# A change to a kernel

A Trainium2 kernel in raw Bass. Each change is traced through the code before it is run; then its result is given, and at the end why.

## The inputs

The reference program's inputs, by name, type and shape:

~~~text
x: float32 [3125, 256]
src: int32 [50000]
dst: int32 [50000]
edge_attr_64: float32 [50000, 64]
edge_weight: float32 [50000]
edge_weight_n2: float32 [50000]
L0_gnn_gamma: float32 [256]
L0_gnn_beta: float32 [256]
L0_gnn_W_in: float32 [256, 256]
L0_gnn_b_in: float32 [256]
L0_gnn_W_out: float32 [256, 256]
L0_gnn_b_out: float32 [256]
L0_gnn_W_x2i: float32 [512, 512]
L0_gnn_b_x2i: float32 [512]
L0_gnn_W_h2h: float32 [256, 512]
L1_gnn_Wl: float32 [3, 256, 256]
L1_gnn_bl: float32 [3, 256]
L1_gnn_Wr: float32 [3, 256, 256]
L1_gnn_We: float32 [3, 256, 64]
L1_gnn_be: float32 [3, 256]
L2_gnn_W_pre: float32 [256, 256]
L2_gnn_b_pre: float32 [256]
L2_gnn_W1: float32 [256, 256]
L2_gnn_b1: float32 [256]
L2_gnn_W2: float32 [256, 256]
L2_gnn_b2: float32 [256]
L2_gnn_W_post: float32 [256, 256]
L2_gnn_b_post: float32 [256]
L3_gnn_W: float32 [256, 256]
L3_gnn_b: float32 [256]
L3_gnn_gamma: float32 [256]
L3_gnn_beta: float32 [256]
~~~

## The kernel

This version passes the check below. Parts that the changes do not touch are left out, as marked.

~~~python
import math
from contextlib import ExitStack
import concourse.bass as bass
from concourse import mybir
F32 = mybir.dt.float32
F16 = mybir.dt.float16
BF16 = mybir.dt.bfloat16
I32 = mybir.dt.int32
U32 = mybir.dt.uint32
ALU = mybir.AluOpType
ACT = mybir.ActivationFunctionType
AX = mybir.AxisListType
P = 125
EPS = 1e-5
WIDE = 4
EC = 8
PIECES = 5
EXACT = 2048
def places(events):
    return {e: n + 1 for n, e in enumerate(events)}
def build_gnn(nc, x, src, dst, edge_attr, edge_w, edge_w2, gamma0, beta0, W_in, b_in, W_out, b_out, W_x2i, b_x2i,
              W_h2h, Wl, bl, Wr, We, be, W_pre, b_pre, W1, b1, W2, b2, W_post, b_post, W3, b3, gamma3, beta3, out):
    N, D = x.shape
    NT = N // P
    E, EA = edge_attr.shape
    EM = E // 128
    TAIL = E - EM * 128
    ET = EM + 1
    CH = -(-ET // EC)
    in_chunk = lambda c: min(EC, ET - EC * c)
    COLS = WIDE * P
    LAYERS = Wl.shape[0]
    RANGES = [(r * WIDE, min(WIDE, NT - r * WIDE)) for r in range(-(-NT // WIDE))]
    NR = len(RANGES)
    ROWS = NT // PIECES
    K0 = 120
    ZERO, REPEAT = 1000, 6
    SLAB = 128 * ZERO * REPEAT
    DUMP = N * N + 2 * N
    CELLS = -(-3 * (DUMP + 512) // SLAB) * SLAB // 3
    cell_mat = nc.dram_tensor("cell_mat", [CELLS, 3], F32, kind="Internal").ap()
    count_mat = nc.dram_tensor("count_mat", [N, N], F16, kind="Internal").ap()
    cell_rows = nc.dram_tensor("cell_rows", [EC * CH, 128], F32, kind="Internal").ap()
    h_d = nc.dram_tensor("h_d", [N, D], F32, kind="Internal").ap()
    hT_d = nc.dram_tensor("hT_d", [2, 128, N], F32, kind="Internal").ap()
    deg_d = nc.dram_tensor("deg_d", [1, N], F32, kind="Internal").ap()
    LAG_C = 6
    LAG = EC * LAG_C
    VALS = 6
    AHEAD = EC + 4
    PEAK_LOADS = 13
    PEAK_TILES = EM // PEAK_LOADS
    PEAK_SLOT, SCALE_SLOT = 37, 38
    IN_STEPS = [(r, t) for r in range(NR) for t in range(NT)]
    NS = len(IN_STEPS)
    GROUPS = [(r, g) for r in range(NR) for g in range(NR)]
    STEPS = [(p, r) for p in range(1, 7) for r in range(NR)]
    LAST_OF = {s: m for m, s in enumerate(STEPS)}
    EPI = [(p, r) for p in range(7) for r in range(NR)]
    OUTS = {0: ["O"], 1: ["O"], 2: ["O"], 3: ["O", "O2"], 4: ["O"], 5: ["O", "O2"], 6: []}
    TRS = {0: [], 1: ["T"], 2: ["T"], 3: ["T", "T2"], 4: [], 5: ["T2"], 6: []}
    TR_AT = places(["w%d" % i for i in range(3 * LAYERS)] + [("feat", t) for t in range(NT)]
# ... lines 63 to 65 left out
    OUT_AT = places(["mean", "var"] + [("feat", t) for t in range(NT)]
                    + [(p, r, s, k) for p, r in EPI for s in OUTS[p] for k in range(RANGES[r][1])])
    NORM = [(p, r) for p, r in EPI if p in (0, 3, 5)]
    GATE_AT = places([(p, r, k) for p, r in NORM for k in range(RANGES[r][1])])
    NORM_AT = places(NORM + [("F", t) for t in range(NT)])
    NAT_AT = places([("feat", t) for t in range(NT)]
                    + [(p, r, k) for p, r in EPI if 1 <= p <= 5 for k in range(RANGES[r][1])])
    AGR_AT = places([(p, r) for p, r in EPI if p >= 4])
    with ExitStack() as ctx:
        def sb(name, shape, dt=F32):
            return ctx.enter_context(nc.sbuf_tensor(name, shape, dt))
        def sem(name):
            return ctx.enter_context(nc.semaphore(name))
        psum = ctx.enter_context(nc.psum_tensor("psum", [128, 8, 512], F32))
        FR = sb("FR", [128, 2 * NT * D])
        AR = sb("AR", [128, 2 * NT * D])
        Q = sb("Q", [128, 11000])
        SA = sb("SA", [128, N])
        ROW = sb("ROW", [128, N])
# ... lines 85 to 94 left out
        nat = lambda a: a.rearrange("p (t f) -> p t f", t=NT)
        Xn = nat(Q[0:P, 0:NT * D])
        Bn = [nat(AR[0:P, i * NT * D:(i + 1) * NT * D]) for i in range(2)]
        feat = [FR[0:P, b * NT * D:(b + 1) * NT * D].bitcast(F16).rearrange("p (t c f) -> p t c f", t=NT, c=2) for b in range(2)]
        ring = FR[:, 0:PIECES * ROWS * COLS // 2]
        parts = FR[0:P, PIECES * ROWS * COLS // 2:PIECES * ROWS * COLS // 2 + NT * D].bitcast(F16).rearrange("p (c t f) -> p c t f", c=2, t=NT)
        ain = AR[:, 0:2 * N].rearrange("p (h n) -> p h n", h=2)
        aout = AR[:, 2 * N:4 * N].rearrange("p (h n) -> p h n", h=2)
        outT = AR[:, NT * D:NT * D + 2 * N].rearrange("p (h n) -> p h n", h=2)
        cells = [Q[0:P, s * 3 * COLS:(s + 1) * 3 * COLS] for s in range(3)]
        q0 = 9 * COLS
        split = [Q[0:P, q0 + s * 2 * COLS:q0 + (s + 1) * 2 * COLS].bitcast(F16).rearrange("p (c q n) -> p c q n", c=2, q=2) for s in range(3)]
        q1 = q0 + 6 * COLS
        counts = [Q[0:P, q1 + s * COLS // 2:q1 + (s + 1) * COLS // 2].bitcast(F16) for s in range(4)]
        q2 = q1 + 2 * COLS
        outw = Q[0:P, q2:q2 + 4 * COLS].bitcast(F16).rearrange("p (k c n) -> p k c n", k=WIDE, c=2)
        XW = NT * D
        h_now = [Q[0:P, XW + s * WIDE * D:XW + (s + 1) * WIDE * D].rearrange("p (k f) -> p k f", k=WIDE) for s in range(2)]
        xo = XW + 2 * WIDE * D
        hT_now = [Q[:, xo + s * 2 * COLS:xo + (s + 1) * 2 * COLS].rearrange("p (h n) -> p h n", h=2) for s in range(2)]
        agg = Q[:, XW:XW + 4 * COLS].rearrange("p (a h n) -> p a h n", a=2, h=2)
        xT = Q[:, XW + 4 * COLS:XW + 6 * COLS].rearrange("p (h n) -> p h n", h=2)
        has_edge = Q[0:96, XW + 6 * COLS:XW + 6 * COLS + (N + 1) // 2].bitcast(BF16)[:, 0:N]
        deg_all = AR[0:96, 0:N]
        w3 = lambda t_, a, k, n: t_[:, a:a + k * n].rearrange("p (k n) -> p k n", k=k)
# ... lines 120 to 134 left out
        def tiny(n, parts_=P):
            so[0] += n
            return small[0:parts_, so[0] - n:so[0]]
        mv_s = [tiny(2 * WIDE).rearrange("p (k c) -> p k c", c=2) for _ in range(2)]
        bn6 = tiny(6 * WIDE).rearrange("p (k c) -> p k c", c=6)
# ... lines 140 to 158 left out
        ROOM = 2.0 ** -max(0, math.ceil(math.log2(2 * E / 65504)))
# ... lines 160 to 162 left out
        std3, scale3, shift3 = gate[:, 0, 4:6], gate[:, 0, 6:8], gate[:, 0, 8:10]
        deg_stage = [gate[0:1, s, 0:COLS] for s in range(2)]
        ones_wide = xT[0:P, 0, 0:128]
        wE_s = gate[:, 0, 256:512]
        acc = lambda m: psum[:, 2 * (m % 2):2 * (m % 2) + 2, 0:COLS]
        trp = psum[:, 4:6, 0:512]
        outp = lambda n: psum[0:P, 6 + n % 2, :]
        ro = [0]
        def carve(n, parts_=128):
            ro[0] += n
            return ROW[0:parts_, ro[0] - n:ro[0]]
        ETP = EC * CH
        cell_f, cell_neg, cell_less, dump, dst_c, free = (carve(ETP) for _ in range(6))
        vals = [carve(3 * EC).rearrange("p (k c) -> p k c", c=3) for _ in range(VALS)]
        at = [carve(EC).bitcast(U32) for _ in range(VALS)]
# ... lines 178 to 181 left out
        own = carve(1)
        zero_block = SA[:, 0:ZERO]
        weights = SA[:, ZERO:ZERO + 5 * ETP].bitcast(BF16).rearrange("p (t c) -> p t c", c=10)
        hT = lambda t: Q[:, XW + (t % 4) * 2 * P:XW + (t % 4 + 1) * 2 * P].rearrange("p (h n) -> p h n", h=2)
        qo = XW + 8 * P
        GAP = NT + 1
        iota16 = Q[:, qo:qo + P * GAP // 2].bitcast(F16).rearrange("p (a b) -> p a b", b=GAP)[:, :, 0:NT]
        qe = qo + P * GAP // 2
        src_i, dst_i = (Q[:, qe + i * ETP:qe + (i + 1) * ETP].bitcast(I32) for i in range(2))
        w_e1, w_e2, src_f = (Q[:, qe + i * ETP:qe + (i + 1) * ETP] for i in range(2, 5))
        iota_f = FR[:, 0:N]
        upper_f = FR[:, 3200:3328]
# ... lines 194 to 201 left out
        before = [Q[:, qe + s * EC * 64:qe + (s + 1) * EC * 64].bitcast(BF16).rearrange("p (k n) -> p k n", k=EC) for s in range(2)]
        OH = NT * (P + 1) // 2
# ... lines 204 to 215 left out
        d_before = lambda t: ded(t // EC)[:, 80 + t % EC:81 + t % EC]
        in_acc = psum[:, 0:2, 0:COLS]
        out_acc = psum[:, 2:4, 0:COLS]
        deg_acc = psum[:, 4, 0:COLS]
        turn = [psum[0:P, 5 + s, :].bitcast(F16).rearrange("p (k c n) -> p k c n", k=WIDE, c=2)[:, :, :, 0:P] for s in range(2)]
        def slot(m, j):
            w = RANGES[STEPS[m][1]][1] * P
            return ring[0:P, j * ROWS * COLS // 2:(j + 1) * ROWS * COLS // 2].bitcast(F16)[:, 0:ROWS * w].rearrange("p (t n) -> p t n", t=ROWS)
        def wide_slot(n, w):
            return ring[0:P, (n % 4) * 3 * COLS:(n % 4) * 3 * COLS + 3 * w]
        names = ("rows_clear norm_in bias_in zeros zeroed edges_in x_in w_in raw_in masks mask_step iota_ready prep cell_ready cells_turned cells_out "
                 "ones_ready stat bias_ready tr_done tr_read out_done out_read nat_ready w_step ocol be_done be_ready "
                 "hT_kept h_kept feat_hi feat_split peak_ready scale0_ready peak_a_ready scale_a_ready peak_read "
                 "abs_done eq_done before_done claim_done free_ready w_ready sum_done ded_read vals_ready attr_hi attr_lo onehot_ready attr_done s_ready "
                 "hi_ready lo_ready count_ready step_done turned in_read deg_read out_mm out_added deg_staged "
                 "gates gate_used mv_ready std_ready norm_ready agr_ready agg_ready piece_used "
                 "link_s flag_ready scale_ready wE_ready max_ready split_hi split_lo w2_in deg_in row_in row_root row_ready "
                 "deg_nat_in root_ready dinv_ready edge_flags wide_deg outT_ready fin_ready last_scales y_stored").split()
        S = {n: sem(n) for n in names}
# ... lines 235 to 238 left out
        landed = [sem(f"landed{s}") for s in range(2)]
        cells_in = [sem(f"cells_in{s}") for s in range(3)]
        count_stored = [sem(f"count_stored{s}") for s in range(4)]
        load_in = [sem(f"load_in{s}") for s in range(PIECES)]
        wide_in = [sem(f"wide_in{s}") for s in range(4)]
        deg_kept = [sem(f"deg_kept{s}") for s in range(2)]
        kept_by = lambda s, sweeps: 16 * sweeps * len(range(s, NR, 2))
        epi_in = [sem(f"epi_in{s}") for s in range(2)]
        in_landed = {0: 16 * ((ET + 1) // 2), 1: 16 * (ET // 2)}
        cell_v = cell_mat[0:N * N, :].rearrange("(t p d) c -> p t (d c)", p=P, d=N)
        count_v = count_mat.rearrange("(t p) d -> p t d", p=P)
        wv = lambda w: w.rearrange("(k p) n -> p k n", p=128)
        attr_main = edge_attr[0:EM * 128, :].rearrange("(p t) a -> p t a", p=128)
        by_node = lambda m: m.rearrange("(t p) f -> p t f", p=P)
        def run_schedule(eng, piece, stage, finish=None, begin=None, end=None, degrees=None):
            def steps(wide):
                before_ = None
                for m, (p, r) in enumerate(STEPS):
                    if r == 0 and begin:
# ... lines 258 to 286 left out
        SRC = {1: Xn, 2: Bn[0], 3: Bn[1], 4: Bn[0], 5: Bn[1], 6: Bn[0]}
        block = ctx.enter_context(nc.Block())
        @block.sync
        def _(sp):
            for a, b in ((src_i, src), (dst_i, dst), (w_e1, edge_w), (w_e2, edge_w2)):
                sp.dma_start(a[:, 0:EM], b[0:EM * 128].rearrange("(p t) -> p t", p=128)).then_inc(S["edges_in"], 16)
                sp.dma_start(a[0:TAIL, EM:ET], b[EM * 128:E].rearrange("(p t) -> p t", p=TAIL), allow_slow_non_contiguous=True).then_inc(S["edges_in"], 16)
            sp.wait_ge(S["zeros"], 1)
            flat = cell_mat.rearrange("a b -> (a b)")
            for j in range(3 * CELLS // SLAB):
                sp.dma_start(flat[j * SLAB:(j + 1) * SLAB].rearrange("(p k a) -> p k a", p=128, k=REPEAT),
                             zero_block.unsqueeze(1).to_broadcast([128, REPEAT, ZERO])).then_inc(S["zeroed"], 16)
            sp.wait_ge(S["feat_split"], 2 * PIECES)
            for i in range(PEAK_LOADS):
                if i >= 2:
                    sp.wait_ge(S["peak_read"], i - 1)
                sp.dma_start(peak_buf[i % 2].rearrange("p (t a) -> p t a", a=EA), attr_main[:, i * PEAK_TILES:(i + 1) * PEAK_TILES, :]).then_inc(peak_in[i % 2], 16)
            sp.wait_ge(S["peak_read"], PEAK_LOADS - 1)
            sp.dma_start(peak_buf[PEAK_LOADS % 2][0:TAIL, 0:EA], edge_attr[EM * 128:E, :]).then_inc(peak_in[PEAK_LOADS % 2], 16)
            for lo, hi in ((0, K0), (K0, P)):
                sp.dma_start(by_node(h_d)[lo:hi], Xn[lo:hi]).then_inc(S["h_kept"], 16)
            sp.wait_ge(S["h_kept"], 32)
            for c in range(CH):
# ... lines 310 to 313 left out
                n = min(EC, EM - EC * c)
                sp.dma_start(attr32[c % 2][:, 0:n], attr_main[:, EC * c:EC * c + n, :]).then_inc(attr_in[c % 2], 16)
                if n < EC:
                    sp.dma_start(attr32[c % 2][0:TAIL, n], edge_attr[EM * 128:E, :]).then_inc(attr_in[c % 2], 16)
            for s in range(2):
                sp.wait_ge(landed[s], in_landed[s])
            sp.wait_ge(S["s_ready"], 2)
            def load_cells(n):
                r, t = IN_STEPS[n]
                c0, w = RANGES[r][0] * P, RANGES[r][1] * P
                for lo, hi in ((0, K0), (K0, P)):
                    sp.dma_start(cells[n % 3][lo:hi, 0:3 * w], cell_v[lo:hi, t, 3 * c0:3 * (c0 + w)]).then_inc(cells_in[n % 3], 16)
            for n in range(3):
                load_cells(n)
            for n, (r, t) in enumerate(IN_STEPS):
                c0, w = RANGES[r][0] * P, RANGES[r][1] * P
                sp.wait_ge(S["count_ready"], n + 1)
                for lo, hi in ((0, K0), (K0, P)):
                    sp.dma_start(count_v[lo:hi, t, c0:c0 + w], counts[n % 4][lo:hi, 0:w]).then_inc(count_stored[n % 4], 16)
                if n + 3 < NS:
                    sp.wait_ge(S["lo_ready"], n + 1)
# ... lines 335 to 339 left out
            def load_epilogue(r):
                t0, nt = RANGES[r]
                for lo, hi in ((0, K0), (K0, P)):
                    sp.dma_start(Xn[lo:hi, t0:t0 + nt], by_node(x)[lo:hi, t0:t0 + nt]).then_inc(epi_in[r % 2], 16)
                    sp.dma_start(h_now[r % 2][lo:hi, 0:nt], by_node(h_d)[lo:hi, t0:t0 + nt]).then_inc(epi_in[r % 2], 16)
                sp.dma_start(hT_now[r % 2][:, :, 0:nt * P], hT_d[:, :, t0 * P:(t0 + nt) * P].rearrange("h p n -> p h n")).then_inc(epi_in[r % 2], 16)
            for s in range(4):
# ... lines 347 to 353 left out
            q0_, qw = RANGES[-1][0] * P, RANGES[-1][1] * P
            sp.dma_start(deg_d[:, q0_:q0_ + qw], deg_stage[(NR - 1) % 2][:, 0:qw]).then_inc(deg_kept[(NR - 1) % 2], 16)
            def load_counts(m, j):
                r = STEPS[m][1]
                c0, w = RANGES[r][0] * P, RANGES[r][1] * P
                for lo, hi in ((0, K0), (K0, P)):
                    sp.dma_start(slot(m, j)[lo:hi], count_v[lo:hi, j * ROWS:(j + 1) * ROWS, c0:c0 + w]).then_inc(load_in[j], 16)
            def load_wide(n):
                r, t = IN_STEPS[n % NS]
                c0, w = RANGES[r][0] * P, RANGES[r][1] * P
                for lo, hi in ((0, K0), (K0, P)):
                    sp.dma_start(wide_slot(n, w)[lo:hi], cell_v[lo:hi, t, 3 * c0:3 * (c0 + w)]).then_inc(wide_in[n % 4], 16)
            for r in range(2, NR):
                sp.wait_ge(S["mv_ready"], NORM_AT[0, r - 2])
                load_epilogue(r)
            sp.wait_ge(S["out_done"], OUT_AT[0, NR - 1, "O", RANGES[-1][1] - 1])
            for a, wt in ((w_pre, W_pre), (w_1, W1), (w_2, W2), (w_post, W_post), (w_3, W3)):
                sp.dma_start(a, wv(wt)).then_inc(S["w2_in"], 16)
            for s in range(2):
                sp.wait_ge(deg_kept[s], kept_by(s, 1))
            def begin(p, wide):
                if p == 1:
                    if wide:
                        for s in range(2):
                            sp.wait_ge(deg_kept[s], kept_by(s, 2))
                    sp.dma_start(deg_all, deg_d.to_broadcast([96, N])).then_inc(S["deg_in"], 16)
                    sp.dma_start(deg_nat, deg_d.rearrange("a (t p) -> p (a t)", p=P), allow_slow_non_contiguous=True).then_inc(S["deg_nat_in"], 16)
                if p == 4:
                    sp.wait_ge(S["agg_ready"], LAST_OF[3, NR - 1] + 1)
                    sp.dma_start(ROW[:, :], deg_d.to_broadcast([128, N])).then_inc(S["row_in"], 16)
            def piece(m, j, wide):
                if wide:
                    for i_ in range(ROWS):
                        n = NS + m * NT + j * ROWS + i_
                        sp.wait_ge(S["piece_used"], n - 3)
                        load_wide(n)
                    return
                if m:
                    sp.wait_ge(S["piece_used"], (m - 1) * PIECES + j + 1)
                load_counts(m, j)
            def degrees():
                for n in range(NS):
                    if n >= 4:
                        sp.wait_ge(S["piece_used"], n - 3)
                    load_wide(n)
                    r, t = IN_STEPS[n]
                    if t == NT - 1:
                        q0_, qw = RANGES[r][0] * P, RANGES[r][1] * P
                        sp.wait_ge(S["deg_staged"], NR + r + 1)
                        sp.dma_start(deg_d[:, q0_:q0_ + qw], deg_stage[r % 2][:, 0:qw]).then_inc(deg_kept[r % 2], 16)
            def end(wide):
                for t in range(NT):
                    sp.wait_ge(S["norm_ready"], NORM_AT["F", t])
                    sp.dma_start(out[t * P:(t + 1) * P, :], Xn[:, t]).then_inc(S["y_stored"], 16)
                sp.wait_ge(S["y_stored"], 16 * NT)
            run_schedule(sp, piece, lambda *_: None, begin=begin, end=end, degrees=degrees)
        @block.gpsimd
        def _(pool):
            pool.memset(ident[:, :], 0.0).then_inc(S["mask_step"], 1)
            pool.memset(upper_f, 1.0).then_inc(S["mask_step"], 1)
            pool.iota(own, pattern=[[0, 1]], base=0, channel_multiplier=1, allow_small_or_imprecise_dtypes=True).then_inc(S["masks"], 1)
            pool.wait_ge(S["mask_step"], 2)
            pool.affine_select(out=ident[:, :], in_=ident[:, :], compare_op=ALU.not_equal, fill=1.0,
                               base=0, pattern=[[-1, 128]], channel_multiplier=1).then_inc(S["masks"], 1)
            pool.affine_select(out=upper_f, in_=upper_f, compare_op=ALU.is_gt, fill=0.0,
                               base=0, pattern=[[1, 128]], channel_multiplier=-1).then_inc(S["masks"], 1)
            pool.wait_ge(S["masks"], 3)
            pool.tensor_copy(upper, upper_f).then_inc(S["masks"], 1)
            pool.tensor_copy(ident16[:, :], ident[:, :]).then_inc(S["masks"], 1)
            pool.iota(iota_f, pattern=[[1, N]], base=-(N // 2), channel_multiplier=0, allow_small_or_imprecise_dtypes=True).then_inc(S["iota_ready"], 1)
            pool.wait_ge(S["iota_ready"], 1)
            pool.tensor_copy(iota16, iota_f.rearrange("p (a b) -> p a b", b=NT)).then_inc(S["iota_ready"], 1)
            pool.dma_start(gamma_b, gamma0.unsqueeze(0).to_broadcast([P, D])).then_inc(S["norm_in"], 16)
            pool.dma_start(beta_b, beta0.unsqueeze(0).to_broadcast([P, D])).then_inc(S["norm_in"], 16)
            for i_, v in enumerate((b_pre, b1, b2, b3, gamma3, beta3, be[0], be[1], be[2])):
                pool.dma_start(cols[:, i_, :], v.rearrange("(h p) -> p h", p=128), allow_slow_non_contiguous=True).then_inc(S["ocol"], 16)
            r1 = lambda v: v.unsqueeze(0)
            pool.wait_ge(S["ones_ready"], 2)
            for q in (0, 32, 64):
                row = lambda b: brow[q + b:q + b + 1, 0:D]
                for a, v in ((row(0), b_in), (brow[q:q + 1, D:2 * D], b_out), (brow[q + 1:q + 2, :], b_x2i),
                             (row(2), bl[0]), (row(3), bl[1]), (row(4), bl[2]), (row(5), b_post)):
                    pool.dma_start(a, r1(v)).then_inc(S["bias_in"], 16)
            pool.wait_ge(S["zeroed"], 16 * (3 * CELLS // SLAB))
            for t in range(ET):
                c, k = divmod(t, EC)
                if k == 0:
                    pool.wait_ge(S["vals_ready"], c + 1)
                if t >= 2:
                    pool.wait_ge(landed[t % 2], 16 * (t // 2))
                pool.indirect_dma_start(out=cell_mat, out_offset=bass.IndirectOffsetOnAxis(ap=at[c % VALS][:, k:k + 1], axis=0),
                                        in_=vals[c % VALS][:, k], in_offset=None, compute_op=ALU.add).then_inc(landed[t % 2], 16)
            for n, (r, t) in enumerate(IN_STEPS):
                w = RANGES[r][1] * P
                pool.wait_ge(cells_in[n % 3], 32 * (n // 3 + 1))
                if n >= 4:
                    pool.wait_ge(count_stored[n % 4], 32 * (n // 4))
                    pool.wait_ge(S["step_done"], n - 3)
                pool.tensor_copy(counts[n % 4][:, 0:w], cells[n % 3][:, 0:3 * w].rearrange("p (n c) -> p n c", c=3)[:, :, 0]).then_inc(S["count_ready"], 1)
        @block.scalar
        def _(act):
            for lo, hi in ((0, K0), (K0, P)):
                act.dma_start(Xn[lo:hi], by_node(x)[lo:hi]).then_inc(S["x_in"], 16)
            for l in range(LAYERS):
                act.dma_start(raw_l[:, l], wv(Wl[l])).then_inc(S["raw_in"], 16)
# ... lines 459 to 479 left out
            def keep(t):
                act.wait_ge(S["tr_read"], TR_AT["feat", t])
                act.dma_start(hT_d[:, :, t * P:(t + 1) * P].rearrange("h p n -> p h n"), hT(t)).then_inc(hT_out[t % 4], 16)
# ... lines 483 to 501 left out
            def load_rows(c):
                if c >= 2:
                    act.wait_ge(S["abs_done"], EC * (c - 1))
                a, b = max(EC * c - 1, 0), min(EC * c + EC + 1, ET)
                i_ = a - (EC * c - 1)
                act.dma_start(rows[c % 2][:, i_:i_ + b - a], cell_rows[a:b, :].unsqueeze(0).to_broadcast([128, b - a, 128])).then_inc(rows_in[c % 2], 16)
            for c in range(2):
                load_rows(c)
            def distance(t):
                c, k = divmod(t, EC)
                if k == 0:
                    act.wait_ge(rows_in[c % 2], 16 * (c // 2 + 1))
                if t >= 2:
                    act.wait_ge(S["eq_done"], t - 1)
                act.activation(apart[t % 2].rearrange("p (j n) -> p j n", j=3), rows[c % 2][:, k:k + 3], ACT.Abs,
                               bias=cell_neg[:, t:t + 1]).then_inc(S["abs_done"], 1)
                if k == 1 and 0 <= c + 1 < CH and c:
                    load_rows(c + 1)
            def equal(t):
                c, k = divmod(t, EC)
                act.wait_ge(S["abs_done"], t + 1)
                act.activation(same[c % 3][:, k], apart[t % 2].rearrange("p (j n) -> p j n", j=3), ACT.Relu, bias=1.0, scale=-1.0).then_inc(S["eq_done"], 1)
            def step_equal(t):
                if t + 1 < ET:
                    distance(t + 1)
                if t < ET:
                    equal(t)
            def attr_hi(c):
                act.wait_ge(attr_in[c % 2], 16 * (c // 2 + 1) + (16 if c == CH - 1 else 0))
                if c >= 2:
                    act.wait_ge(S["attr_done"], EC * (c - 1))
                if c == 0:
                    act.wait_ge(S["scale_a_ready"], 1)
                n = in_chunk(c)
                act.activation(attr16[c % 2][:, 0:n, 0], attr32[c % 2][:, 0:n], ACT.Copy, scale=scale_a).then_inc(S["attr_hi"], 1)
            def sums_out(c):
                n = in_chunk(c)
                act.wait_ge(S["sum_done"], EC * c + n)
                if c >= 2:
                    act.wait_ge(S["vals_ready"], c - 1)
                act.activation(ded_s[c % 2], ded(c)[:, 0:88], ACT.Copy).then_inc(S["ded_read"], 1)
# ... lines 543 to 558 left out
            act.wait_ge(S["attr_done"], ET)
            act.activation(SA[:, 0:4 * COLS].rearrange("p (b n) -> p b n", b=4), psum[:, 0:4, 0:COLS], ACT.Copy, scale=unscale_a).then_inc(S["s_ready"], 1)
            def turned(n):
                r, t = IN_STEPS[n]
                nt, tt = RANGES[r][1], t % WIDE
                act.wait_ge(S["step_done"], n + 1)
                if tt == 0 and n:
                    act.wait_ge(S["out_mm"], r * NR + t // WIDE)
                act.activation(outw[:, 0:nt, :, tt * P:(tt + 1) * P], turn[n % 2][:, 0:nt], ACT.Copy).then_inc(S["turned"], 1)
                if t == NT - 1:
                    c0, w = RANGES[r][0] * P, nt * P
                    act.activation(ain[:, :, c0:c0 + w], in_acc[:, :, 0:w], ACT.Copy, scale=unscale0).then_inc(S["in_read"], 1)
            for n, (r, t) in enumerate(IN_STEPS):
                w = RANGES[r][1] * P
                act.wait_ge(cells_in[n % 3], 32 * (n // 3 + 1))
                if n >= 3:
                    act.wait_ge(S["step_done"], n - 2)
# ... lines 576 to 594 left out
            def deviations(p, r):
                nt = RANGES[r][1]
                act.wait_ge(S["mv_ready"], NORM_AT[p, r])
                act.activation(std_s[r % 2][:, 0:nt], mv_s[r % 2][:, 0:nt, 1], ACT.Sqrt, bias=eps[0:P, :]).then_inc(S["std_ready"], 1)
# ... lines 599 to 603 left out
            def evac_T(p, r, s, to):
                w = RANGES[r][1] * P
                act.wait_ge(S["tr_done"], TR_AT[p, r, s])
                act.activation(to[:, :, 0:w], trp[:, :, 0:w], ACT.Copy).then_inc(S["tr_read"], 1)
# ... lines 608 to 682 left out
                def normalise(r):
                    t0, nt = RANGES[r]
                    act.wait_ge(S["last_scales"], r + 1)
                    for k in range(nt):
                        act.activation(Xn[:, t0 + k], Xn[:, t0 + k], ACT.Identity, bias=last_shift[r % 2][:, k:k + 1],
                                       scale=last_rstd[r % 2][:, k:k + 1]).then_inc(S["norm_ready"], 1)
# ... lines 689 to 696 left out
        def _(pe):
# ... lines 698 to 760 left out
            def claim(t):
                if t == 0:
                    pe.wait_ge(S["eq_done"], 1)
                    pe.wait_ge(S["be_ready"], 1)
                    pe.matmul(d_claim(0), same[0][:, 0, 1], weights[:, 0, 1:2], start=True, stop=True, skip_group_check=True).then_inc(S["claim_done"], 1)
                    return
                u = t - 1
                pe.wait_ge(S["w_ready"], t)
                pe.matmul(d_claim(t), same[u // EC % 3][:, u % EC, 2], w_now[u % 4][:, 0:1], start=True, stop=True, skip_group_check=True).then_inc(S["claim_done"], 1)
# ... lines 770 to 783 left out
            def attributes(t):
                c, k = divmod(t, EC)
                if k == 0:
                    pe.wait_ge(S["attr_lo"], c + 1)
                pe.wait_ge(S["onehot_ready"], t + 1)
                own_attr = attr16[c % 2][:, k].rearrange("p c a -> p (c a)")
                for a, (t0, nt) in zip(attr_acc, RANGES):
                    last = pe.matmul(a, own_attr, onehot[t % 3][:, t0:t0 + nt], start=t == 0, stop=t == ET - 1, skip_group_check=True)
                last.then_inc(S["attr_done"], 1)
# ... lines 793 to 835 left out
            def turns(n):
                r, t = IN_STEPS[n]
                if n >= 2:
                    pe.wait_ge(S["turned"], n - 1)
                for k in range(RANGES[r][1]):
                    for c in range(2):
                        last = pe.transpose(turn[n % 2][:, k, c], split[n % 3][:, c, 1, k * P:(k + 1) * P], ident16[0:P, 0:P])
                return last
# ... lines 844 to 868 left out
            def wait_out(n):
                if n - 2 in readers:
                    s_, v_ = readers[n - 2]
                    pe.wait_ge(S[s_], v_)
# ... lines 873 to 896 left out
            def piece(m, j, wide):
# ... lines 898 to 916 left out
                for i_ in range(ROWS):
                    t = j * ROWS + i_
                    if wide:
                        n = NS + m * NT + t
                        pe.wait_ge(wide_in[n % 4], 32 * (n // 4 + 1))
                        for hh in range(2):
                            f = slice(hh * 128, (hh + 1) * 128)
# ... lines 924 to 948 left out
            def transposes(p, r, s, from_):
                t0, nt = RANGES[r]
                pe.wait_ge(S["tr_read"], TR_AT[p, r, s] - 1)
                for hh in range(2):
                    for k in range(nt):
                        last = pe.transpose(trp[:, hh, k * P:(k + 1) * P], from_[:, t0 + k, hh * 128:(hh + 1) * 128], ident[0:P, 0:P])
                last.then_inc(S["tr_done"], 1)
# ... lines 956 to 986 left out
            def begin(p, wide):
                if p == 1:
                    return
                if p == 2:
                    pe.wait_ge(S["tr_read"], TR_AT["W_pre"] - 1)
# ... lines 992 to 1010 left out
            def degrees():
                pe.wait_ge(S["wide_deg"], 1)
                pe.wait_ge(S["deg_read"], NR)
                for n, (r, t) in enumerate(IN_STEPS):
                    w = RANGES[r][1] * P
                    pe.wait_ge(wide_in[n % 4], 32 * (n // 4 + 1))
                    if t == 0 and r:
                        pe.wait_ge(S["deg_read"], NR + r)
                    pe.matmul(deg_acc[:, 0:w], ones_wide, wide_slot(n, w).rearrange("p (n c) -> p n c", c=3)[:, :, 0],
                              start=t == 0, stop=t == NT - 1, skip_group_check=True).then_inc(S["piece_used"], 1)
                pe.wait_ge(S["deg_read"], 2 * NR)
            def end(wide):
                for t in range(NT):
                    r = t // WIDE
                    pe.wait_ge(S["outT_ready"], r + 1)
                    if t < 2:
                        pe.wait_ge(S["tr_read"], TR_AT["F", 0] - 1)
                    else:
                        pe.wait_ge(S["gate_used"], len(GATE_AT) + t - 1)
                    for hh in range(2):
                        last = pe.transpose(trp[0:P, t % 2, hh * 128:(hh + 1) * 128], outT[:, hh, t * P:(t + 1) * P], ident[:, :])
                    last.then_inc(S["tr_done"], 1)
            run_schedule(pe, piece, stage, begin=begin, end=end, degrees=degrees)
        @block.vector
        def _(dve):
            links, links_at_branch = [0], []
            def link(ins):
                links[0] += 1
                ins.then_inc(S["link_s"], 1)
                dve.wait_ge(S["link_s"], links[0])
# ... lines 1041 to 1045 left out
            dve.memset(ones16, 1.0)
            dve.memset(src_f, float(N))
            dve.memset(dst_c, float(N + 875))
            dve.memset(peak, 0.0)
            dve.memset(peaks_w, 0.0)
            dve.memset(peaks_a, 0.0)
            link(dve.memset(weights, 0.0))
            link(dve.memset(weights[:, :, 0], 1.0))
            dve.wait_ge(S["edges_in"], 128)
            dve.wait_ge(S["masks"], 1)
            main, tail = (slice(0, 128), slice(0, EM)), (slice(0, TAIL), slice(EM, ET))
            for s in (main, tail):
                dve.tensor_copy(src_f[s], src_i[s])
                last = dve.tensor_copy(dst_c[s], dst_i[s])
            link(last)
            link(dve.scalar_tensor_tensor(out=cell_f, in0=src_f, scalar=float(N), in1=dst_c, op0=ALU.mult, op1=ALU.add))
            dve.sem_inc(S["cell_ready"], 1)
            for q in range(4):
                last = dve.tensor_scalar(dump.rearrange("p (t q) -> p t q", q=4)[:, :, q], cell_f.rearrange("p (t q) -> p t q", q=4)[:, :, q],
                                         0.0, float(DUMP + 128 * q), ALU.mult, ALU.add)
            link(last)
            link(dve.tensor_scalar(dump, dump, own, None, ALU.add))
            link(dve.tensor_tensor(cell_less, cell_f, dump, ALU.subtract))
            link(dve.tensor_scalar(cell_neg, cell_f, -1.0, None, ALU.mult))
            link(dve.tensor_scalar(dst_c, dst_c, float(-(N // 2)), None, ALU.add))
            for b, w_e in enumerate((w_e1, w_e2)):
                for s in (main, tail):
# ... lines 1073 to 1101 left out
            dve.wait_ge(S["masks"], 5)
            link(dve.tensor_tensor(pick_f, ident[0:96, 0:6], ident[0:96, 32:38], ALU.add))
            dve.tensor_tensor(pick, pick_f, ident[0:96, 64:70], ALU.add).then_inc(S["bias_ready"], 1)
            def three_parts(v, rest_, a16, targets):
                link(dve.tensor_copy(a16[0], v))
                link(dve.tensor_tensor(rest_, v, a16[0], ALU.subtract))
                link(dve.tensor_copy(a16[1], rest_))
                link(dve.tensor_tensor(rest_, rest_, a16[1], ALU.subtract))
                dve.tensor_copy(targets[0:1, :], a16[0][0:1, :])
                dve.tensor_copy(targets[32:33, :], a16[1][32:33, :])
                return dve.tensor_copy(targets[64:65, :], rest_[64:65, :])
            over = lambda v: v.unsqueeze(1).to_broadcast([P, NT, D])
            dve.wait_ge(S["out_done"], 1)
# ... lines 1115 to 1129 left out
            link(dve.tensor_tensor(Xn, Xn, over(mean_b), ALU.mult))
            dve.tensor_tensor(Xn, Xn, over(beta_b), ALU.add).then_inc(S["stat"], 1)
            dve.wait_ge(S["stat"], 3)
            for g in range(PIECES):
# ... lines 1134 to 1148 left out
            link(dve.tensor_scalar(power2.bitcast(I32), power2.bitcast(I32), 0x7F800000, None, ALU.bitwise_and))
            link(dve.tensor_scalar(scale0.bitcast(I32), power2.bitcast(I32), -1.0, float(254 << 23), ALU.mult, ALU.add))
            dve.tensor_scalar(unscale0, power2[:, 0:1], power2[:, 1:2], 2.0 ** -14 / ROOM, ALU.mult, ALU.mult)
            dve.tensor_scalar(scale0[:, 0:1], scale0[:, 0:1], 2.0 ** 14, None, ALU.mult)
# ... lines 1153 to 1163 left out
            def earlier(c):
                n = in_chunk(c)
                dve.wait_ge(S["eq_done"], EC * c + n)
                if c >= 2:
                    dve.wait_ge(S["sum_done"], EC * (c - 1))
                dve.tensor_tensor(before[c % 2][:, 0:n], same[c % 3][:, 0:n, 1], upper.unsqueeze(1).to_broadcast([128, n, 128]), ALU.mult).then_inc(S["before_done"], 1)
            def values(c):
                n, s = in_chunk(c), c % VALS
                now = slice(EC * c, EC * c + n)
                dve.wait_ge(S["ded_read"], c + 1)
                if c >= VALS:
                    for q in range(2):
                        dve.wait_ge(landed[q], 16 * (EC // 2) * (c - VALS + 1))
                dve.tensor_reduce(vals[s][:, 0:n], ded_s[c % 2][:, 0:9 * n].rearrange("p (k c i) -> p k c i", c=3, i=3), AX.X, ALU.add)
                link(dve.scalar_tensor_tensor(out=hold[:, 0:n], in0=ded_s[c % 2][:, 80:80 + n], scalar=0.5, in1=free[:, now], op0=ALU.is_lt, op1=ALU.mult))
                link(dve.tensor_tensor(go[:, 0:n], hold[:, 0:n], cell_less[:, now], ALU.mult))
                link(dve.tensor_tensor(at[s][:, 0:n], go[:, 0:n], dump[:, now], ALU.add))
                dve.sem_inc(S["vals_ready"], 1)
            def attr_low(c):
                n = in_chunk(c)
                dve.wait_ge(S["attr_hi"], c + 1)
                dve.scalar_tensor_tensor(out=attr16[c % 2][:, 0:n, 1], in0=attr32[c % 2][:, 0:n], scalar=scale_a, in1=attr16[c % 2][:, 0:n, 0],
                                         op0=ALU.mult, op1=ALU.subtract).then_inc(S["attr_lo"], 1)
            def one_hot(t):
                if t >= 3:
                    dve.wait_ge(S["attr_done"], t - 2)
                dve.tensor_scalar(onehot[t % 3], iota16, dst_c[:, t:t + 1], None, ALU.is_equal).then_inc(S["onehot_ready"], 1)
            earlier(0)
            for t in range(ET + LAG + EC):
# ... lines 1193 to 1223 left out
            dve.tensor_scalar(SA[:, 4 * COLS:6 * COLS].rearrange("p (b n) -> p b n", b=2), psum[:, 4:6, 0:COLS], unscale_a, None, ALU.mult)
            dve.tensor_scalar(SA[:, 6 * COLS:N], psum[:, 6, 0:N - 6 * COLS], unscale_a, None, ALU.mult).then_inc(S["s_ready"], 1)
            def added(i):
                r, g = GROUPS[i]
                c0, w = RANGES[g][0] * P, RANGES[g][1] * P
                dve.wait_ge(S["out_mm"], i + 1)
                to = aout[:, :, c0:c0 + w]
                if r == 0:
                    dve.tensor_scalar(to, out_acc[:, :, 0:w], unscale0, None, ALU.mult).then_inc(S["out_added"], 1)
                else:
                    dve.wait_ge(S["out_added"], i - NR + 1)
                    dve.scalar_tensor_tensor(out=to, in0=out_acc[:, :, 0:w], scalar=unscale0, in1=to, op0=ALU.mult, op1=ALU.add).then_inc(S["out_added"], 1)
            def degree(r, again):
                c0, w = RANGES[r][0] * P, RANGES[r][1] * P
                i = r + (NR if again else 0)
                if r >= 2 or again:
                    dve.wait_ge(deg_kept[r % 2], (kept_by(r % 2, 1) if again else 0) + 16 * (r // 2))
                dve.tensor_copy(deg_stage[r % 2][:, 0:w], deg_acc[0:1, 0:w]).then_inc(S["deg_staged"], 1)
                dve.tensor_reduce(top_deg[:, r:r + 1], deg_acc[0:1, 0:w], AX.X, ALU.max)
                dve.tensor_scalar(ROW[:, c0:c0 + w], deg_acc[:, 0:w], 1.0, None, ALU.max).then_inc(S["deg_read"], 1)
                dve.wait_ge(S["deg_read"], i + 1)
                link(dve.reciprocal(ROW[:, c0:c0 + w], ROW[:, c0:c0 + w]))
# ... lines 1246 to 1264 left out
            def moments(p, r):
                t0, nt = RANGES[r]
                for k in range(nt):
# ... lines 1268 to 1270 left out
                    if p == 0:
# ... lines 1272 to 1275 left out
                        link(dve.tensor_tensor(h, h, g, ALU.mult))
                        dve.tensor_tensor(h, h, n, ALU.add).then_inc(S["gate_used"], 1)
                        dve.wait_ge(S["gate_used"], GATE_AT[p, r, k])
                        link(dve.tensor_tensor(Xn[:, t], Xn[:, t], h, ALU.add))
                    else:
                        dve.tensor_tensor(Xn[:, t], Xn[:, t], g, ALU.add).then_inc(S["gate_used"], 1)
                        dve.wait_ge(S["gate_used"], GATE_AT[p, r, k])
                    link(dve.bn_stats(bn6[:, k], Xn[:, t]))
# ... lines 1284 to 1286 left out
            def normal(p, r):
                t0, nt = RANGES[r]
                dve.wait_ge(S["std_ready"], NORM_AT[p, r])
                mv = mv_s[r % 2]
                if NORM_AT[p, r] > 1:
                    dve.wait_ge(S["norm_ready"], NORM_AT[p, r] - 1)
                link(dve.reciprocal(rstd[:, 0:nt], std_s[r % 2][:, 0:nt]))
                for k in range(nt):
                    last = dve.tensor_scalar(Xn[:, t0 + k], Xn[:, t0 + k], mv[:, k, 0:1], rstd[:, k:k + 1], ALU.subtract, ALU.mult)
                last.then_inc(S["norm_ready"], 1)
# ... lines 1297 to 1332 left out
            def degrees():
                links[0] = links_at_branch[0]
                link(dve.memset(ones_wide, 1.0))
                dve.sem_inc(S["wide_deg"], 1)
                for r in range(NR):
                    dve.wait_ge(S["piece_used"], (r + 1) * NT)
                    degree(r, True)
# ... lines 1340 to 1391 left out
            def end(wide):
# ... lines 1393 to 1400 left out
                def scales(r):
                    nt, h = RANGES[r][1], r % 2
                    dve.wait_ge(S["std_ready"], len(NORM) + r + 1)
                    if r >= 2:
                        dve.wait_ge(S["norm_ready"], NORM_AT["F", sum(RANGES[r - 2]) - 1])
                    link(dve.reciprocal(last_rstd[h][:, 0:nt], last_std[h][:, 0:nt]))
                    dve.scalar_tensor_tensor(out=last_shift[h][:, 0:nt], in0=last_mv[h][:, 0:nt, 0], scalar=-1.0, in1=last_rstd[h][:, 0:nt],
                                             op0=ALU.mult, op1=ALU.mult).then_inc(S["last_scales"], 1)
                for r, (t0, nt) in enumerate(RANGES):
                    for k in range(nt):
                        t = t0 + k
                        dve.wait_ge(S["tr_done"], TR_AT["F", t])
                        dve.tensor_tensor(Xn[:, t], Xn[:, t], trp[0:P, t % 2, 0:D], ALU.add).then_inc(S["gate_used"], 1)
                        dve.wait_ge(S["gate_used"], len(GATE_AT) + t + 1)
                        link(dve.bn_stats(bn6[:, k], Xn[:, t]))
# ... lines 1416 to 1421 left out
_INS = ['x', 'src', 'dst', 'edge_attr_64', 'edge_weight', 'edge_weight_n2', 'L0_gnn_gamma', 'L0_gnn_beta', 'L0_gnn_W_in',
# ... lines 1423 to 1425 left out
def kernel(**inputs):
# ... lines 1427 to 1432 left out
    for name in _INS:
        a = _np.ascontiguousarray(inputs[name])
        arrays[f"in_{name}"] = a
        args.append(nc.dram_tensor(f"in_{name}", a.shape, _mybir.dt.from_np(a.dtype), kind="ExternalInput").ap())
    out = nc.dram_tensor("out_0", arrays["in_x"].shape, F32, kind="ExternalOutput").ap()
# ... lines 1438 to 1441 left out
~~~

## The check

Each version is built for the chip and then run in the instruction-level simulator with its race detector on. The run must end, and the outputs must be finite and agree with the reference within bounds. A version can fail by a data race, a semaphore race, a deadlock, NaN or inf, wrong values, a read of memory that it has not written, or a refusal by the build. The simulator fills memory that was never written with NaN and refuses most reads of bytes that still belong to an earlier tile.

## Change 1, to the kernel above

~~~diff
--- before.py
+++ after.py
@@ -34,9 +34,11 @@
     NR = len(RANGES)
     ROWS = NT // PIECES
     K0 = 120
-    ZERO, REPEAT = 1000, 6
+    ZERO, REPEAT = 1024, 5
     SLAB = 128 * ZERO * REPEAT
-    DUMP = N * N + 2 * N
+    SPAN = 512
+    PITCH = (NR - 1) * SPAN + 128
+    DUMP = N * PITCH + PITCH + 1024
     CELLS = -(-3 * (DUMP + 512) // SLAB) * SLAB // 3
     cell_mat = nc.dram_tensor("cell_mat", [CELLS, 3], F32, kind="Internal").ap()
     count_mat = nc.dram_tensor("count_mat", [N, N], F16, kind="Internal").ap()
@@ -101,8 +103,8 @@
         ain = AR[:, 0:2 * N].rearrange("p (h n) -> p h n", h=2)
         aout = AR[:, 2 * N:4 * N].rearrange("p (h n) -> p h n", h=2)
         outT = AR[:, NT * D:NT * D + 2 * N].rearrange("p (h n) -> p h n", h=2)
-        cells = [Q[0:P, s * 3 * COLS:(s + 1) * 3 * COLS] for s in range(3)]
-        q0 = 9 * COLS
+        cells = [Q[0:P, s * 3 * SPAN:s * 3 * SPAN + 3 * COLS] for s in range(3)]
+        q0 = 9 * SPAN
         split = [Q[0:P, q0 + s * 2 * COLS:q0 + (s + 1) * 2 * COLS].bitcast(F16).rearrange("p (c q n) -> p c q n", c=2, q=2) for s in range(3)]
         q1 = q0 + 6 * COLS
         counts = [Q[0:P, q1 + s * COLS // 2:q1 + (s + 1) * COLS // 2].bitcast(F16) for s in range(4)]
@@ -222,7 +224,7 @@
             w = RANGES[STEPS[m][1]][1] * P
             return ring[0:P, j * ROWS * COLS // 2:(j + 1) * ROWS * COLS // 2].bitcast(F16)[:, 0:ROWS * w].rearrange("p (t n) -> p t n", t=ROWS)
         def wide_slot(n, w):
-            return ring[0:P, (n % 4) * 3 * COLS:(n % 4) * 3 * COLS + 3 * w]
+            return ring[0:P, (n % 4) * 3 * SPAN:(n % 4) * 3 * SPAN + 3 * w]
         names = ("rows_clear norm_in bias_in zeros zeroed edges_in x_in w_in raw_in masks mask_step iota_ready prep cell_ready cells_turned cells_out "
                  "ones_ready stat bias_ready tr_done tr_read out_done out_read nat_ready w_step ocol be_done be_ready "
                  "hT_kept h_kept feat_hi feat_split peak_ready scale0_ready peak_a_ready scale_a_ready peak_read "
@@ -245,7 +247,7 @@
         kept_by = lambda s, sweeps: 16 * sweeps * len(range(s, NR, 2))
         epi_in = [sem(f"epi_in{s}") for s in range(2)]
         in_landed = {0: 16 * ((ET + 1) // 2), 1: 16 * (ET // 2)}
-        cell_v = cell_mat[0:N * N, :].rearrange("(t p d) c -> p t (d c)", p=P, d=N)
+        cell_v = cell_mat[0:N * PITCH, :].rearrange("(t p d) c -> p t (d c)", p=P, d=PITCH)
         count_v = count_mat.rearrange("(t p) d -> p t d", p=P)
         wv = lambda w: w.rearrange("(k p) n -> p k n", p=128)
         attr_main = edge_attr[0:EM * 128, :].rearrange("(p t) a -> p t a", p=128)
@@ -320,9 +322,9 @@
             sp.wait_ge(S["s_ready"], 2)
             def load_cells(n):
                 r, t = IN_STEPS[n]
-                c0, w = RANGES[r][0] * P, RANGES[r][1] * P
+                a, w = r * SPAN, RANGES[r][1] * P
                 for lo, hi in ((0, K0), (K0, P)):
-                    sp.dma_start(cells[n % 3][lo:hi, 0:3 * w], cell_v[lo:hi, t, 3 * c0:3 * (c0 + w)]).then_inc(cells_in[n % 3], 16)
+                    sp.dma_start(cells[n % 3][lo:hi, 0:3 * w], cell_v[lo:hi, t, 3 * a:3 * (a + w)]).then_inc(cells_in[n % 3], 16)
             for n in range(3):
                 load_cells(n)
             for n, (r, t) in enumerate(IN_STEPS):
@@ -360,9 +362,9 @@
                     sp.dma_start(slot(m, j)[lo:hi], count_v[lo:hi, j * ROWS:(j + 1) * ROWS, c0:c0 + w]).then_inc(load_in[j], 16)
             def load_wide(n):
                 r, t = IN_STEPS[n % NS]
-                c0, w = RANGES[r][0] * P, RANGES[r][1] * P
+                a, w = r * SPAN, RANGES[r][1] * P
                 for lo, hi in ((0, K0), (K0, P)):
-                    sp.dma_start(wide_slot(n, w)[lo:hi], cell_v[lo:hi, t, 3 * c0:3 * (c0 + w)]).then_inc(wide_in[n % 4], 16)
+                    sp.dma_start(wide_slot(n, w)[lo:hi], cell_v[lo:hi, t, 3 * a:3 * (a + w)]).then_inc(wide_in[n % 4], 16)
             for r in range(2, NR):
                 sp.wait_ge(S["mv_ready"], NORM_AT[0, r - 2])
                 load_epilogue(r)
@@ -1058,7 +1060,11 @@
                 dve.tensor_copy(src_f[s], src_i[s])
                 last = dve.tensor_copy(dst_c[s], dst_i[s])
             link(last)
-            link(dve.scalar_tensor_tensor(out=cell_f, in0=src_f, scalar=float(N), in1=dst_c, op0=ALU.mult, op1=ALU.add))
+            link(dve.tensor_scalar(cell_less, dst_c, float(COLS), None, ALU.is_ge))
+            for r in range(2, NR):
+                link(dve.scalar_tensor_tensor(out=cell_less, in0=dst_c, scalar=float(r * COLS), in1=cell_less, op0=ALU.is_ge, op1=ALU.add))
+            link(dve.scalar_tensor_tensor(out=cell_less, in0=cell_less, scalar=float(SPAN - COLS), in1=dst_c, op0=ALU.mult, op1=ALU.add))
+            link(dve.scalar_tensor_tensor(out=cell_f, in0=src_f, scalar=float(PITCH), in1=cell_less, op0=ALU.mult, op1=ALU.add))
             dve.sem_inc(S["cell_ready"], 1)
             for q in range(4):
                 last = dve.tensor_scalar(dump.rearrange("p (t q) -> p t q", q=4)[:, :, q], cell_f.rearrange("p (t q) -> p t q", q=4)[:, :, q],
~~~

### Trace

1. The diff, hunk by hunk.
   - Hunk 1: `ZERO, REPEAT` go to 1024 and 5, so `SLAB` changes. `SPAN` and `PITCH` are new, and `DUMP` and `CELLS` follow from them. It touches `cell_mat`, `zero_block`, the base of `weights` in `SA`, and the count on semaphore `zeroed`.
   - Hunk 2: `cells` slots get pitch 3*SPAN in `Q`, and `q0` moves, with `q1` and `q2` after it.
   - Hunk 3: `wide_slot` pitch in `ring` (part of `FR`).
   - Hunk 4: `cell_v` is a view with row pitch `PITCH`.
   - Hunks 5 and 6: `load_cells` and `load_wide` start at `r * SPAN`.
   - Hunk 7: Vector instructions form the padded column in `cell_less`, then `cell_f`.

2. Sizes. `psum[:, 6, 0:N - 6 * COLS]` with COLS = 4*125 = 500 needs N above 3000. `iota_f = FR[:, 0:N]` lies beside `upper_f` at 3200. N is a multiple of 125, and `ROWS = NT // PIECES` with five pieces covering all tiles makes N a multiple of 625. So N = 3125, NT = 25, NR = 7, with the last range one tile wide. PITCH = 6*512 + 128 = 3200. DUMP = 3125*3200 + 3200 + 1024 = 10,004,224. The largest dump index is DUMP + 384 + 127 = 10,004,735, below 2^24, so fp32 holds every cell number exactly.

3. Does `CELLS` still count whole slabs? SLAB = 128*1024*5 = 655,360. The need is 3*(10,004,224 + 512) = 30,014,208 elements, which is 45.8 slabs, rounded up to 46. 46*655,360 = 30,146,560. The digits sum to 25, so this is not a multiple of 3, and `// 3` gives CELLS = 10,048,853, with 3*CELLS = 30,146,559, one short of 46 slabs. In the old code SLAB = 768,000 is a multiple of 3, so nothing was lost.

4. What does the zeroing loop then do? `for j in range(3 * CELLS // SLAB)` is 30,146,559 // 655,360 = 45 trips. Trip j = 0 writes elements 0 to 655,359. A middle trip, j = 22, writes from 14,417,920. The last, j = 44, ends at 45*655,360 = 29,491,200. No printed line writes zeros after that point. The gpsimd wait `16 * (3 * CELLS // SLAB)` is 720, which 45 DMAs of 16 reach, so there is no hang and no out-of-bounds write; the loss is silent.

5. Which cells are left? 29,491,200 / 3 = cell 9,830,400, and divided by PITCH 3200 that is row 3072 exactly. Rows 3072 to 3124 of `cell_mat`, the pad cell area and all dump cells were never zeroed. `cell_mat` is Internal DRAM, and the only other writer printed is the indirect DMA with `compute_op=ALU.add`. By the Trainium skill's DMA page, an accumulate reads its destination and writes it later, so it adds to the unwritten content there rather than replacing it. Edges cannot cover every cell anyway, as the matrix is sparse.

6. Who reads them? `load_cells(n)` with n = 24 has (r, t) = (0, 24): rows 3000 to 3124, partitions 0 to 124. Partitions 72 to 124 hold rows 3072 to 3124. Memory never written is NaN, so the load into `cells[24 % 3]` = `cells[0]` reads NaN there. Behind that load, gpsimd runs `pool.tensor_copy(counts[n % 4][:, 0:w], ...)` and stores counts to `count_mat`; `turned` evacuates transposes derived from the same step. This is certain on any schedule. Even earlier, edges sent to dump cells at 10,004,224 and above, and the pad cell, accumulate onto NaN, though those cells are not loaded again.

7. `cells` and `Q` space: the slots start at 0, 1536 and 3072, each 1500 wide. q0 = 4608, q1 = 7608, q2 = 8608, and `outw` ends at 8608 + 2000 = 10,608, inside 11,000. The slots do not overlap, so this place closes.

8. `wide_slot`: the fourth slot starts at 4608 and ends at 6108. `ring` has 5*5*500/2 = 6250 columns, and `parts` starts at 6250. It closes.

9. `weights` at `SA[:, 1024:1024 + 5 * ETP]`: does it fit in 3125? With D = 256 (the 2*128 halves), XW = 6400, qo = 7400 and qe = 7400 + 125*26//2 = 9025. Five edge columns from qe must fit in 11,000, so 5*ETP is at most 1975 and the end is at most 2999. It fits. The memset of `zero_block` is in omitted lines; the name carries the new width.

10. View bounds: `cell_mat[0:N * PITCH, :]` is 10,000,000 rows, below CELLS. For r = 6, a = 3072 and w = 125, so 3*(a + w) = 9591, within a row of 9600. Only the columns actually loaded matter; the gap of 12 after each span is skipped by w = 500. It closes.

11. New Vector chain: `cell_less` is written whole by `tensor_scalar(cell_less, dst_c, float(COLS), None, ALU.is_ge)` before any read, and every instruction passes through `link`, which waits for its completion. For dst = 499 the count is 0 and the column 499. For dst = 500 the column is 512, which `r * SPAN` with r = 1 expects. For dst = 3124 the count is 6 and the column 3124 + 72 = 3196, inside the last range's 3072 to 3196. The pad has dst 4000, count 6, column 4072, so its cell is 10,000,000 + 4072 = 10,004,072, above all rows and below DUMP. Operands are fp32 in SBUF starting at partition 0. The later `cell_less` write by subtract follows after links, so no hazard opens. The mapping is right.

12. Weighing: layout, mapping and space hold. The lost element in `CELLS` drops the 46th zero slab, so the load of tile 24 reads NaN from unwritten DRAM. The cause is a read of unwritten memory (G); because such memory is filled with NaN, the way it should show first is a NaN on the way. A pass would need that slab written, and no printed line writes it.

Verdict before the run: it produces NaN or inf (chance of passing: 3 in 100).

### Result

The version produced NaN or inf.

~~~text
NonfiniteError: cell_mat has 72000 nan elements, 40%
~~~

## Trying a fix

Steps 3 to 6 found this fault. The message fits the first `load_cells(24)` DMA: 120 partitions by 1500 elements make 180,000. Partitions 72 to 119, 48 of them, hold rows from 3072 on, and 48*1500 is 72,000, or 40%.

~~~diff
--- before.py
+++ after.py
@@ -40,5 +40,5 @@
     PITCH = (NR - 1) * SPAN + 128
     DUMP = N * PITCH + PITCH + 1024
-    CELLS = -(-3 * (DUMP + 512) // SLAB) * SLAB // 3
+    CELLS = -(-(DUMP + 512) // SLAB) * SLAB
     cell_mat = nc.dram_tensor("cell_mat", [CELLS, 3], F32, kind="Internal").ap()
     count_mat = nc.dram_tensor("count_mat", [N, N], F16, kind="Internal").ap()
~~~

`CELLS` becomes 16*655,360 = 10,485,760, so `3 * CELLS` is exactly 48 slabs and both uses of `3 * CELLS // SLAB` give 48. Every row and dump cell is zeroed, and `zeroed` reaches 768. The tensor grows by about 5 MB, with no cell index changed. The remaining risk is a fault of the padded layout in left-out lines, such as another user of `Q`; the printed layout closes, so a pass is likely. Chance of passing: 87 in 100.

The patched version passed the check.

The pass confirms that the version with the new `CELLS` line meets the check; the patched version was not run on a chip. The patch cures the fault: 48 whole slabs hold all cells, and loop and wait agree. It costs two slabs of zeroing beyond the 46 that the need asks for, about 5 MB more of `cell_mat`, and keeps the whole padded layout.

## Why change 1 failed

The rule is plain arithmetic in the code: a size rounded to whole slabs stays whole through `// 3` and a second division only if the rounded size divides by 3. The old `SLAB`, 768,000, is itself a multiple of 3, which protected the same lines for any number of slabs; 46 of the new slabs are not a multiple of 3. A chip could give wrong values too (not run): the code adds edges to, and reads as counts, cells nobody zeroed.

The trace in hindsight. The forecast was right. Steps 3 to 5 decided it, and they hold; step 6 named the reader, tile 24, and the message confirms it. One clause of step 6 is false: gpsimd's `pool.tensor_copy` only fills `counts`, and the store to `count_mat` is a DMA that the sync engine issues after `count_ready`. Step 9 left the memset of `zero_block` to omitted lines. The NaN under dump cells in step 6 has the same cause, and the patched version zeroes those cells. Its pass settles, for the check, the doubts over spans, `weights` and the column mapping in steps 7 and 9 to 11.

To carry over. When a block size changes, recheck every floor division that assumed it divides evenly: here a size rounded down through `// 3` and then divided again lost a whole block from the loop and from its wait alike.
